# A change to a kernel

A Trainium2 kernel in raw Bass. Each change is traced through the code before it is run; then its result is given, and at the end why.

## The inputs

From the reference program:

~~~python
kernel_name = 'mk_sandwich_d1_jaxref_r8_4fcaf9'
~~~

The reference program's inputs, by name, type and shape:

~~~text
L0_attn_x: float32 [32, 256, 128]
L0_attn_in_proj_w: float32 [128, 512]
L0_attn_conv_w: float32 [256, 1, 3]
L0_attn_conv_b: float32 [256]
L0_attn_x_proj_w: float32 [256, 288]
L0_attn_dt_proj_w: float32 [256, 256]
L0_attn_dt_proj_b: float32 [256]
L0_attn_out_proj_w: float32 [256, 128]
L0_attn_A_log: float32 [256, 16]
L0_attn_D_param: float32 [256]
L0_ffn_gate_w: float32 [16, 128]
L0_ffn_Wg: float32 [16, 256, 128]
L0_ffn_Wu: float32 [16, 256, 128]
L0_ffn_Wd: float32 [16, 128, 256]
L0_ffn_Ws_g: float32 [256, 128]
L0_ffn_Ws_u: float32 [256, 128]
L0_ffn_Ws_d: float32 [128, 256]
~~~

## The kernel

This version passes the check below. Parts that the changes do not touch are left out, as marked.

~~~python
from contextlib import ExitStack
import numpy as np
import concourse.bass as bass
from concourse import mybir
F32 = mybir.dt.float32
BF16 = mybir.dt.bfloat16
ALU = mybir.AluOpType
ACT = mybir.ActivationFunctionType
AX = mybir.AxisListType
P = 128
EPS = 1e-5
LOG = "natural_log"
LOG_EXP = "natural_log_exp_and_others"
def build(nc, a, out):
    B, S, DM = a["x"].shape
    TOK = B * S
    TILES = TOK // P
    DI = a["w_z"].shape[1]
    H2 = DI // P
    NG = DI // 64
    NSP = 8
    PAIRS = B // 2
    N = 2 * S
    CH = N // P
    STEPS = H2 * 4
    ITEMS = 2 * STEPS
    SPI = 2
    x_v = a["x"].rearrange("b (c p) d -> p (b c) d", p=P)
    out_v = out.rearrange("b (c p) d -> p (b c) d", p=P)
    bc_rows = nc.dram_tensor("bc_rows", (2, 32, N), F32, kind="Internal").ap()
    with ExitStack() as top:
        def sb(name, shape, dt=F32, ctx=top):
            return ctx.enter_context(nc.sbuf_tensor(name, shape, dt))
        def sem(name, ctx=top):
            return ctx.enter_context(nc.semaphore(name))
        X = sb("X", [P, TILES, DM])
        ident = sb("ident", [P, P])
        stats = sb("stats", [P, TILES, 6])
        mv = sb("mv", [P, TILES, 2])
        lnv = sb("lnv", [P, TILES])
        rstd = sb("rstd", [P, TILES])
        eps = sb("eps", [P, 1])
        xhT = sb("xhT", [P, B, S + 2])
        O = xhT[:, :, 0:S].rearrange("p b (c d) -> p b c d", d=DM)
        x_back = [sem(f"x_back{i}") for i in range(2)]
        mamba(nc, a, X, xhT, O, ident, stats, mv, lnv, rstd, eps, x_v, bc_rows, x_back,
              dict(B=B, S=S, DM=DM, TILES=TILES, DI=DI, H2=H2, NG=NG, NSP=NSP, PAIRS=PAIRS, N=N,
                   CH=CH, STEPS=STEPS, ITEMS=ITEMS, SPI=SPI))
        experts(nc, a, X, O, xhT, ident, eps, out_v, x_back, dict(B=B, S=S, DM=DM, TILES=TILES))
def mamba(nc, a, X, xhT, O, ident, stats, mv, lnv, rstd, eps, x_v, bc_rows, x_back, k):
    B, S, DM, TILES, DI, H2, NG = (k[n] for n in ("B", "S", "DM", "TILES", "DI", "H2", "NG"))
# ... lines 52 to 58 stand in the diff
            return ctx.enter_context(nc.sbuf_tensor(name, shape, dt))
        def sem(name):
            return ctx.enter_context(nc.semaphore(name))
        w_z = sb("w_z", [P, DI])
        w_conv = sb("w_conv", [P, 3, DI])
        conv_b = sb("conv_b", [P, H2])
        w_delta = sb("w_delta", [P, 2, DI])
        w_bc = sb("w_bc", [P, 2, 32])
        dt_b = sb("dt_b", [P, H2])
        w_out = sb("w_out", [P, 2, DM])
        decay = sb("decay", [P, NG * NSP])
        dskip = sb("dskip", [P, H2])
        neg_ident = sb("neg_ident", [P, P])
        zeros = sb("zeros", [P, 2 * SPI, 1])
        skip_diag = sb("skip_diag", [P, H2, P])
        fold = sb("fold", [P, 64])
        uz = sb("uz", [P, 2, 4, N])
        dd = sb("dd", [P, 2, H2, N])
        delta, absx = dd[:, 0], dd[:, 1]
        relux = sb("relux", [P, H2, N])
        logx = sb("logx", [P, H2, N])
        dup = sb("dup", [P, 2, 2, H2, 2, N])
        bcf = sb("bcf", [32, N])
        b_dup = sb("b_dup", [P, 2, NSP, N])
        c_dup = X[:].rearrange("p (k t) d -> p k (t d)", k=2).rearrange("p k (s n) -> p k s n", s=NSP)
        states = sb("states", [P, RING, SPI, N])
        da = ctx.enter_context(nc.psum_tensor("da", [P, 3, SPI, N], F32))
        yp = ctx.enter_context(nc.psum_tensor("yp", [P, N], F32))
        mp = ctx.enter_context(nc.psum_tensor("mp", [P, N], F32))
        xh = dup[:, 1, 0].rearrange("p h g (c d) -> p (h g) c d", d=DM)
        w_xdT = dup[:, 1, 1, 0, 0, :].rearrange("p (k n) -> p k n", k=2)
        w_dt = dup[:, 1, 1, 0, 1, :].rearrange("p (k n) -> p k n", k=2)
        w_rest = dup[:, 1, 1, 1].rearrange("p g n -> p (g n)")
        w_u = w_rest[:, 0:DI]
# ... lines 93 to 95 left out
        QT, QP = TILES // 4, PAIRS // 4
# ... lines 97 to 102 left out
        id_zero = sem("id_zero")
        id_ready = sem("id_ready")
        pads_ready = sem("pads_ready")
        eps_ready = sem("eps_ready")
        exp_ready = sem("exp_ready")
        decay_ready = sem("decay_ready")
        wc_ready = sem("wc_ready")
        skip_ready = sem("skip_ready")
        wp_ready = sem("wp_ready")
        wd_ready = sem("wd_ready")
        stats_ready = sem("stats_ready")
        mv_ready = sem("mv_ready")
        ln_ready = sem("ln_ready")
        rstd_ready = sem("rstd_ready")
        xh_ready = sem("xh_ready")
        tp_ready = sem("tp_ready")
        tp_free = sem("tp_free")
        da_ready = sem("da_ready")
        dbu_ready = sem("dbu_ready")
        scan_done = sem("scan_done")
        hc_dve = sem("hc_dve")
        hc_pool = sem("hc_pool")
        sum_done = sem("sum_done")
        gate_done = sem("gate_done")
        mp_ready = sem("mp_ready")
        mp_free = sem("mp_free")
        silu_done = sem("silu_done")
        sp_exp = sem("sp_exp")
        sp_one = sem("sp_one")
        sp_log = sem("sp_log")
        sp_lost = sem("sp_lost")
        sp_sum = sem("sp_sum")
        zeros_set = sem("zeros_set")
        delta_ready = sem("delta_ready")
# ... lines 137 to 146 stand in the diff
            if is_at(n, 0):
                return 9 + stage - (stage > OUT)
            if is_at(n, PAIRS - 1):
                return 8 * n + 6
            return 8 * n + 8 + stage
        def over_pairs(eng, body):
            body(0, 0, 0, True, False)
            with eng.Fori(0, (PAIRS - 4) // 2) as j:
                body(2 * j + 1, 1, j, False, False)
                body(2 * j + 2, 0, j + 1, False, False)
            for n in range(PAIRS - 3, PAIRS):
                body(n, n % 2, n // 2, False, n == PAIRS - 1)
        def item(i):
            return i // 8, SPI * (i % 8 // 2), i % 2
        ON_POOL = (1, 4, 7, 10, 13)
        POOL_C = len(ON_POOL)
        DVE_C = ITEMS - POOL_C
        BUFFER = (0, 1, 2, 0, 1, 2, 0, 2, 0, 2, 0, 1, 2, 0, 1, 2)
        SOFT, SOFT_FIRST, BEFORE_SOFT, AFTER_SOFT = 1, 2, 4, 11
        def on_pool(i):
            return i in ON_POOL
        def pool_c(n, i):
            return POOL_C * n + sum(j <= i for j in ON_POOL)
        def dve_c(n, i):
            return DVE_C * n + i + 1 - sum(j <= i for j in ON_POOL)
        def user_before(i):
            j = i - 1
            while BUFFER[j % ITEMS] != BUFFER[i]:
                j -= 1
            return j
        def soft(m):
            return da[:, SOFT_FIRST if is_at(m, 0) else SOFT]
# ... lines 179 to 185 stand in the diff
                if not (isinstance(no, int) and no == 0):
                    pe.wait_ge(mp_free, no)
                u = uz[:, 1 - par, 2:4, :]
                if stage in (CONV0, CONV1):
                    h = stage - CONV0
                    for tap in range(3):
                        last = nc.tensor.matmul(mp[:].rearrange("p (b t) -> p b t", b=2),
                                                w_conv[:, tap, h * P:(h + 1) * P],
                                                xhT[:, bass.ds(2 * m, 2), tap:tap + S], start=(tap == 0), stop=(tap == 2))
                elif stage in (Z0, Z1):
                    h = stage - Z0
                    last = nc.tensor.matmul(mp[:].rearrange("p (b t) -> p b t", b=2),
                                            w_z[:, h * P:(h + 1) * P],
                                            xhT[:, bass.ds(2 * m, 2), 1:S + 1], start=True, stop=True)
                elif stage in (DELTA0, DELTA1):
                    h = stage - DELTA0
                    pe.wait_ge(silu_done, m + 1)
                    for c in range(2):
                        last = nc.tensor.matmul(mp[:], w_delta[:, c, h * P:(h + 1) * P], u[:, c, :],
                                                start=(c == 0), stop=(c == 1))
                elif stage == BC:
                    for c in range(2):
                        last = nc.tensor.matmul(mp[0:32, :], w_bc[:, c, :], u[:, c, :], start=(c == 0), stop=(c == 1))
                last.then_inc(mp_ready, 1)
            def output(m, par, no):
                pe.wait_ge(mp_free, no)
                pe.wait_ge(gate_done, 2 * m + 2)
                for c in range(CH):
                    for h in range(H2):
                        last = nc.tensor.matmul(mp[:, c * DM:(c + 1) * DM], uz[:, par, h, c * P:(c + 1) * P],
                                                w_out[:, h, :], start=(h == 0), stop=(h == 1))
                last.then_inc(mp_ready, 1)
            def sums(m, par, step):
                h, q = step // 4, step % 4
                if q == 0:
                    if not (is_at(m, 0) and h == 0):
                        pe.wait_ge(gate_done, 2 * m + h)
                    nc.tensor.matmul(yp[:], skip_diag[:, h, :], uz[:, 1 - par, 2 + h, :], start=True, stop=False,
                                     skip_group_check=True)
                pe.wait_ge(hc_dve, dve_c(m, 2 * step + 1))
                if on_pool(2 * step) or on_pool(2 * step + 1):
                    pe.wait_ge(hc_pool, pool_c(m, 2 * step + 1))
                for s in range(SPI):
                    for i in range(2):
                        last = nc.tensor.matmul(yp[64 * i:64 * i + 64, :], fold[:], states[:, (2 * step + i) % RING, s, :],
                                                start=False, stop=(q == 3 and s == SPI - 1), skip_group_check=True)
                last.then_inc(sum_done, 1)
            def softplus(m):
                pe.wait_ge(sp_lost, m + 1)
                for h in range(H2):
                    nc.tensor.matmul(soft(m)[:, h, :], neg_ident[:], logx[:, h, :], start=False, stop=False,
                                     skip_group_check=True)
                    last = nc.tensor.matmul(soft(m)[:, h, :], neg_ident[:], relux[:, h, :], start=False, stop=True,
                                            skip_group_check=True)
                last.then_inc(sp_sum, 1)
            def turn(q):
                for n in range(QP * q, QP * q + QP):
                    pe.wait_ge(xh_ready, CH * (n + 1))
                    if n >= 4:
                        pe.wait_ge(tp_free, n - 3)
                    for c in range(CH):
                        last = nc.tensor.transpose(tp[:, n % 4, c * P:(c + 1) * P], xh[:, n % 4, c, :], ident[:])
                    last.then_inc(tp_ready, 1)
            pe.wait_ge(id_ready, 1)
            turn(0)
            pe.wait_ge(w_loaded, SMALL)
            pe.wait_ge(wc_ready, 1)
            pe.wait_ge(pads_ready, 2)
            pe.wait_ge(tp_free, 1)
            project(CONV0, 0, 0, before(CONV0))
            project(CONV1, 0, 0, before(CONV1))
            for c in range(2):
                for r in range(2):
                    last = nc.tensor.matmul(wp[:, c, 0:DI], w_xdT[:, r, c * P:(c + 1) * P], w_dt[:, r, :],
                                            start=(r == 0), stop=(r == 1))
            last.then_inc(wp_ready, 1)
            pe.wait_ge(wd_ready, 1)
            project(DELTA0, 0, 0, before(DELTA0))
            project(DELTA1, 0, 0, before(DELTA1))
            project(BC, 0, 0, before(BC))
            pe.wait_ge(skip_ready, H2 + 2)
            softplus(0)
            turn(1)
            project(Z0, 0, 0, before(Z0))
            turn(2)
            project(Z1, 0, 0, before(Z1))
            turn(3)
            for no, stage in enumerate((CONV0, CONV1)):
                project(stage, 1, 1, len(BEFORE) + no)
# ... lines 275 to 284 stand in the diff
                            output(n - 1, 1 - par, no)
                    elif s in (CONV0, CONV1):
                        if not is_at(n, PAIRS - 2, PAIRS - 1):
# ... lines 288 to 297 stand in the diff
        @block.scalar
        def _(act):
            def free(n, i):
                if on_pool(i):
                    act.wait_ge(scan_done, ITEMS * n + i + 1)
                else:
                    act.wait_ge(hc_dve, dve_c(n, i))
            def decays(n, par, uses, first, last, i):
                h, s0, g = item(i)
                factors = da[:, BUFFER[i]]
                if i in (0, 8):
                    act.wait_ge(dup_in[par][i // 8], 64 * uses + 64)
                j = user_before(i)
                if not (first and j < 0):
                    if i == AFTER_SOFT and not last:
                        act.wait_ge(du_ready, n + 2)
                    elif j >= 0:
                        free(n, j)
                    else:
                        free(n - 1, j + ITEMS)
                if (first and j < 0) or i == AFTER_SOFT or not on_pool(j % ITEMS):
                    nc.scalar.activation(first_columns(factors), zeros[:], ACT.Copy)
                src = dup[:, par, 0, h, g, :].rearrange("p (b t) -> p b t", b=2)
                for s in range(SPI):
                    col = (2 * h + g) * NSP + s0 + s
                    ins = nc.scalar.activation(factors[:, s, :].rearrange("p (b t) -> p b t", b=2)[:, :, 1:S], src[:, :, 1:S],
                                               ACT.Exp, scale=decay[:, col:col + 1])
                ins.then_inc(da_ready, 1)
            def evacuate(stage, m, par, no):
                act.wait_ge(mp_ready, no + 1)
                if stage in (CONV0, CONV1):
                    h = stage - CONV0
                    last = nc.scalar.activation(uz[:, 1 - par, 2 + h, :], mp[:], ACT.Identity, bias=conv_b[:, h:h + 1])
                elif stage in (Z0, Z1):
                    last = nc.scalar.activation(uz[:, par, stage - Z0, :], mp[:], ACT.Copy)
                elif stage in (DELTA0, DELTA1):
                    h = stage - DELTA0
                    nc.scalar.activation(absx[:, h, :], mp[:], ACT.Abs, bias=dt_b[:, h:h + 1])
                    last = nc.scalar.activation(relux[:, h, :], mp[:], ACT.Relu, bias=dt_b[:, h:h + 1])
                elif stage == OUT:
                    last = nc.scalar.activation(O[:, bass.ds(2 * m, 2)], mp[:].rearrange("p (b c d) -> p b c d", b=2, d=DM),
                                                ACT.Copy)
                last.then_inc(mp_free, 1)
# ... lines 341 to 343 left out
            def log(m):
                if not is_at(m, 0):
# ... lines 346 to 350 left out
            def softplus(m):
                act.wait_ge(sp_sum, m + 1)
                nc.scalar.activation(delta, soft(m), ACT.Copy, scale=-1.0).then_inc(delta_ready, 1)
            def parts(m, par, uses, no):
                act.wait_ge(mp_ready, no + 1)
                if not is_at(m, 0):
                    act.wait_ge(rows_out[1 - par], 16 * (uses + par))
# ... lines 358 to 370 left out
            act.dma_start(conv_rows, a["conv_w"].unsqueeze(0).broadcast_to([P, 3, DI])).then_inc(conv_loaded, 16)
# ... lines 372 to 377 left out
            evacuate(CONV0, 0, 0, before(CONV0))
            evacuate(CONV1, 0, 0, before(CONV1))
# ... lines 380 to 383 left out
            nc.scalar.preload_act_table_set(LOG_EXP)
            inverse(1, QT, TILES)
            evacuate(DELTA0, 0, 0, before(DELTA0))
            evacuate(DELTA1, 0, 0, before(DELTA1))
            negative_exp(0, before(DELTA1))
            log(0)
            parts(0, 0, 0, before(BC))
            softplus(0)
            turned(1)
            evacuate(Z0, 0, 0, before(Z0))
            turned(2)
            evacuate(Z1, 0, 0, before(Z1))
            turned(3)
            evacuate(CONV0, 1, 1, len(BEFORE))
            act.wait_ge(tp_free, PAIRS)
            act.wait_ge(decay_ready, 2)
            act.wait_ge(zeros_set, 1)
            def body(n, par, uses, first, last):
                nxt = uses + par if not isinstance(n, int) else (n + 1) // 2
                for s in range(STEPS):
                    for i in (2 * s, 2 * s + 1):
                        decays(n, par, uses, first, last, i)
                        if i == 6 and not last:
                            log(n + 1)
                    no = place(n, s - 1)
                    if s == 0:
                        if last:
                            act.wait_ge(mp_free, 8 * n + 6)
                            nc.scalar.activation(uz[:, par, 0:2, :], uz[:, par, 0:2, :], ACT.Silu).then_inc(silu_done, 1)
                        else:
                            evacuate(CONV1, n + 1, 1 - par, 8 if first else 8 * n + 7)
                            act.wait_ge(mp_free, 9 if first else 8 * n + 8)
                            nc.scalar.activation(uz[:, par, :, :], uz[:, par, :, :], ACT.Silu).then_inc(silu_done, 1)
                        nc.scalar.preload_act_table_set(LOG_EXP)
# ... lines 418 to 430 stand in the diff
                            act.wait_ge(dup_in[par][1], 64 * uses + 64)
                        evacuate(s - 1, n + 1, 1 - par, no)
                        if s == DELTA1 + 1:
                            negative_exp(n + 1, no)
            over_pairs(act, body)
            evacuate(OUT, PAIRS - 1, (PAIRS - 1) % 2, 8 * (PAIRS - 1) + 7)
            act.wait_ge(mp_free, 8 * (PAIRS - 1) + 8)
        @block.gpsimd
# ... lines 439 to 446 stand in the diff
            nc.gpsimd.memset(ident[:], 0.0).then_inc(id_zero, 1)
            pool.wait_ge(id_zero, 1)
            nc.gpsimd.affine_select(out=ident[:], in_=ident[:], compare_op=ALU.not_equal, fill=1.0,
                                    base=0, pattern=[[-1, P]], channel_multiplier=1).then_inc(id_ready, 1)
            nc.gpsimd.memset(xhT[:, :, 0:1], 0.0).then_inc(pads_ready, 1)
            nc.gpsimd.memset(xhT[:, :, SP1 - 1:SP1], 0.0).then_inc(pads_ready, 1)
            nc.gpsimd.memset(zeros[:], 0.0).then_inc(zeros_set, 1)
            def body(n, par, uses, first, last):
                for i in range(ITEMS):
                    h, s0, g = item(i)
                    if i in (0, 8):
                        pool.wait_ge(dup_in[par][h], 64 * uses + 64)
                    if i == 0:
                        pool.wait_ge(b_in[par], 32 * uses + 32)
                    if i % 2 == 0 and not (first and i < RING):
                        pool.wait_ge(sum_done, STEPS * n + (i - RING) // 2 + 1)
                    nc.gpsimd.tensor_tensor(states[:, i % RING], b_dup[:, par, s0:s0 + SPI, :],
                                            dup[:, par, 1, h, g, :].unsqueeze(1).broadcast_to([P, SPI, N]),
                                            ALU.mult).then_inc(dbu_ready, 1)
                    if on_pool((i - LAG) % ITEMS):
                        if i >= LAG:
                            times_c(n, par, uses, i - LAG)
                        elif not first:
                            times_c(n - 1, 1 - par, 0, i - LAG + ITEMS)
            over_pairs(pool, body)
            for i in ON_POOL:
                if i >= ITEMS - LAG:
                    times_c(PAIRS - 1, (PAIRS - 1) % 2, 0, i)
        @block.vector
        def _(dve):
            def times_c(n, par, i):
                s0 = item(i)[1]
                dve.wait_ge(scan_done, ITEMS * n + i + 1)
                nc.vector.tensor_tensor(states[:, i % RING], da[:, BUFFER[i]], c_dup[:, par, s0:s0 + SPI, :], ALU.mult
# ... lines 481 to 488 left out
            def gate(n, par, h):
                dve.wait_ge(sum_done, STEPS * n + 4 * h + 4)
# ... lines 491 to 507 left out
            nc.vector.memset(eps[:], EPS).then_inc(eps_ready, 1)
            dve.wait_ge(x_in[0], 16)
            statistics(0, QT)
            dve.wait_ge(w_loaded, SMALL)
            nc.vector.tensor_scalar(decay[:], decay[:], 60.0, None, ALU.min).then_inc(decay_ready, 1)
            dve.wait_ge(conv_loaded, 16)
            nc.vector.tensor_tensor(w_conv[:], conv_rows, w_u.unsqueeze(1).broadcast_to([P, 3, DI]), ALU.mult
                                    ).then_inc(wc_ready, 1)
            dve.wait_ge(id_ready, 1)
            for h in range(H2):
                nc.vector.tensor_scalar(skip_diag[:, h, :], ident[:], dskip[:, h:h + 1], None, ALU.mult).then_inc(skip_ready, 1)
            nc.vector.tensor_scalar(neg_ident[:], ident[:], -1.0, None, ALU.mult).then_inc(skip_ready, 1)
            nc.vector.tensor_tensor(fold[:], ident[:, 0:64], ident[:, 64:P], ALU.add).then_inc(skip_ready, 1)
            dve.wait_ge(rstd_ready, 1)
            norm(0)
            dve.wait_ge(exp_ready, 1)
            nc.vector.tensor_scalar(decay[:], decay[:], -1.0, None, ALU.mult).then_inc(decay_ready, 1)
            for i in range(1, 4):
                dve.wait_ge(x_in[i], 16)
                statistics(i * QT, (i + 1) * QT)
            dve.wait_ge(rstd_ready, 2)
            norm(1)
            lost(0)
            inputs(0, 0)
            norm(2)
            norm(3)
            def body(n, par, uses, first, last):
                for i in range(ITEMS):
                    ring, factors = states[:, i % RING], da[:, BUFFER[i]]
                    dve.wait_ge(da_ready, ITEMS * n + i + 1)
                    dve.wait_ge(dbu_ready, ITEMS * n + i + 1)
                    to = ring if on_pool(i) else factors
                    nc.vector.tensor_tensor_scan(to.rearrange("p s t -> p (s t)"), factors.rearrange("p s t -> p (s t)"),
                                                 ring.rearrange("p s t -> p (s t)"),
# ... lines 542 to 549 stand in the diff
                        gate(n - 1, 1 - par, 1)
                    if i == 6 and not last:
                        lost(n + 1)
                    if i == 9 and not last:
                        inputs(n + 1, 1 - par)
                    if i == 11:
                        gate(n, par, 0)
            over_pairs(dve, body)
            times_c(PAIRS - 1, (PAIRS - 1) % 2, ITEMS - 1)
            gate(PAIRS - 1, (PAIRS - 1) % 2, 1)
            dve.wait_ge(gate_done, 2 * PAIRS)
        @block.sync
# ... lines 562 to 570 stand in the diff
                        for sh in range(2):
# ... lines 572 to 585 stand in the diff
                    sp.wait_ge(xh_ready, TILES // 2 * (m + 1))
# ... lines 587 to 593 stand in the diff
                    sp.wait_ge(w_loaded, SMALL)
                sp.dma_start(X[:, i * QT:(i + 1) * QT, :], x_v[:, i * QT:(i + 1) * QT, :]).then_inc(x_in[i], 16)
            spread(0, 0, 0)
            spread(1, 1, 0)
            with sp.Fori(0, (PAIRS - 2) // 2) as j:
                spread(2 * j + 2, 0, j + 1)
                spread(2 * j + 3, 1, j + 1)
# ... lines 601 to 607 stand in the diff
                sp.wait_ge(hc_pool, POOL_C * (PAIRS - 1 + i))
                sp.dma_start(X[:, half, :], x_v[:, half, :]).then_inc(x_back[i], 16)
def experts(nc, a, X, O, xhT, ident, eps, out_v, x_back, k):
    B, S, DM, TILES = (k[n] for n in ("B", "S", "DM", "TILES"))
    E, F = a["wgT"].shape[1:]
    CAP = int(S * 2.0 / E)
    FH = F // P
    PAIRS, N, CH = B // 2, 2 * S, 2 * S // P
    GB = P // E
    GROUPS = B // GB
    SLOTS = E * CAP
    EG = SLOTS // P
    Y = O
    with ExitStack() as ctx:
        def sb(name, shape, dt=F32, c=ctx):
            return c.enter_context(nc.sbuf_tensor(name, shape, dt))
        def ps(name, shape, c):
            return c.enter_context(nc.psum_tensor(name, shape, F32))
        def sems(c, *names):
            return [c.enter_context(nc.semaphore(n)) for n in names]
        mvf = sb("mvf", [P, TILES, 2])
        rstdf = sb("rstdf", [P, TILES])
        gate_wT = sb("gate_wT", [P, E])
        wsgT = sb("wsgT", [P, F])
        wsuT = sb("wsuT", [P, F])
        wsdT = sb("wsdT", [P, FH, DM])
        mask_e = sb("mask_e", [P, E])
        mask_b = sb("mask_b", [P, GB])
        pick_b = sb("pick_b", [P, GB, P], BF16)
        row_t = sb("row_t", [P, S])
        col_t = sb("col_t", [P, 2])
        idx_x = sb("idx_x", [P, GROUPS, SLOTS], BF16)
        slot_i = sb("slot_i", [P, EG, GROUPS, GB])
        slot_w = sb("slot_w", [P, EG, GROUPS, GB])
        def normed(dve, dst, t):
            return nc.vector.tensor_scalar(dst, X[:, bass.ds(t, 1), :], mvf[:, bass.ds(t, 1), 0], rstdf[:, bass.ds(t, 1)],
                                           ALU.subtract, ALU.mult)
        with ExitStack() as c:
            G4 = 4
            GP, GT = PAIRS // G4, TILES // G4
# ... lines 648 to 655 left out
            hT = sb("hT", [P, GP, N], c=c)
            gl = sb("gl", [P, FH, N], c=c)
            hs = sb("hs", [P, FH, N], c=c)
            tp, lp, yp = ps("tp3", [P, N], c), ps("lp3", [P, N], c), ps("yp3", [P, N], c)
            gp, up = ps("gp", [P, FH, N], c), ps("up", [P, FH, N], c)
# ... lines 661 to 671 left out
            me = mask_e[:].unsqueeze(2).broadcast_to([P, E, CAP])
# ... lines 673 to 686 left out
                with eng.Fori(0, G4 - 2) as j:
                    body(j + 1)
            LAST = range(PAIRS - GP, PAIRS)
            @block.sync
            def _(sp):
                for tile, name in ((gate_wT, "gate_wT"), (wsgT, "wsgT"), (wsuT, "wsuT"), (wsdT, "wsdT")):
                    sp.dma_start(tile[:], a[name]).then_inc(wf_loaded, 16)
            @block.gpsimd
            def _(pool):
                nc.gpsimd.memset(mask_e[:], 0.0).then_inc(ones_set, 1)
                nc.gpsimd.memset(mask_b[:], 1.0).then_inc(ones_set, 1)
                nc.gpsimd.iota(i_t[:], pattern=[[1, S]], base=0, channel_multiplier=0).then_inc(iota_ready, 1)
                nc.gpsimd.iota(i_p[:], pattern=[[P, 2]], base=0, channel_multiplier=1).then_inc(iota_ready, 1)
                pool.wait_ge(ones_set, 2)
                nc.gpsimd.affine_select(out=mask_b[:], in_=mask_b[:], compare_op=ALU.is_ge, fill=0.0, base=0,
                                        pattern=[[-E, GB]], channel_multiplier=1).then_inc(masks_ready, 1)
                pool.wait_ge(masks_ready, 1)
                nc.gpsimd.affine_select(out=mask_b[:], in_=mask_b[:], compare_op=ALU.is_ge, fill=0.0, base=E - 1,
                                        pattern=[[E, GB]], channel_multiplier=-1).then_inc(masks_ready, 1)
                for n in range(GB):
                    if n:
                        pool.wait_ge(masks_ready, n + 2)
                    nc.gpsimd.affine_select(out=mask_e[:], in_=mask_e[:], compare_op=ALU.not_equal, fill=1.0,
                                            base=-E * n, pattern=[[-1, E]], channel_multiplier=1).then_inc(masks_ready, 1)
                for half in range(2):
                    pool.wait_ge(x_back[half], 16)
                    with pool.Fori(half * PAIRS // 2, (half + 1) * PAIRS // 2) as n:
                        pool.wait_ge(on_ready, CH * n + CH)
                        gx = X[:, bass.ds(CH * n, CH), :].rearrange("p (b c) d -> p b c d", c=2)
                        nc.gpsimd.tensor_tensor(gx, gx, O[:, bass.ds(2 * n, 2)], ALU.add).then_inc(x_ready, 1)
                for g in range(GROUPS):
                    pool.wait_ge(found, GROUPS * (CAP // 8 - 1) + g + 1)
                    nc.gpsimd.tensor_tensor(w_x[:, g].rearrange("p (e c) -> p e c", e=E), me,
                                            best[:, g].unsqueeze(1).broadcast_to([P, E, CAP]), ALU.mult).then_inc(w_expanded, 1)
# ... lines 721 to 726 stand in the diff
                    act.wait_ge(l_ready, g + 1)
                    nc.scalar.activation(r[:, bass.ds(g * GT, GT)], lno[:, l, bass.ds(g * GT, GT)], ACT.Exp,
                                         scale=-0.5).then_inc(r_ready, 1)
                def inverse_o(g):
                    inverse(g, mvo, rstdo, 0, mo_ready, lo_ready, ro_ready)
                def inverse_x(g):
                    inverse(g, mvf, rstdf, 1, mx_ready, lx_ready, rx_ready)
                def turned(n, i):
                    act.wait_ge(tp_ready, n + 1)
                    if not is_at(n, 0, 1, 2, 3):
                        act.wait_ge(up_ready, FH * (n - 3))
                    nc.scalar.activation(hT[:, i, :], tp[:], ACT.Copy).then_inc(hT_ready, 1)
                def gelus(n):
                    for h in range(FH):
                        act.wait_ge(gp_ready, FH * n + h + 1)
                        if not is_at(n, 0):
                            act.wait_ge(hs_ready, FH * (n - 1) + h + 1)
                        nc.scalar.activation(gl[:, h], gp[:, h], ACT.Gelu).then_inc(gl_ready, 1)
                def evacuate(n):
                    act.wait_ge(yp_ready, n + 1)
                    nc.scalar.activation(Y[:, bass.ds(2 * n, 2)], yp[:].rearrange("p (b c d) -> p b c d", b=2, d=DM),
                                         ACT.Copy).then_inc(yp_free, 1)
                def body(g):
                    for i in range(GP):
                        n = GP * g + i
                        gelus(n)
                        if i == 1:
                            inverse_o(g + 1)
                        if i < 3:
                            turned(n + 1, i + 1)
                            evacuate(n)
                        else:
                            inverse_x(g + 1)
# ... lines 760 to 774 left out
                act.wait_ge(yp_free, PAIRS)
            @block.vector
            def _(dve):
# ... lines 778 to 802 left out
                def norm(n, par):
                    if not is_at(n, 0, 1):
# ... lines 805 to 812 left out
                def products(n):
                    if not is_at(n, 0):
# ... lines 815 to 819 left out
                def body(g):
                    for i in range(GP):
# ... lines 822 to 828 left out
                        elif i == 1:
                            norm_o(g + 1)
                        elif i == 2:
# ... lines 832 to 842 left out
                nc.vector.tensor_copy(pick_b[:], mask_b[:].unsqueeze(2).broadcast_to([P, GB, P])).then_inc(copied, 1)
# ... lines 844 to 854 left out
                dve.wait_ge(lp_free, PAIRS)
# ... lines 856 to 858 left out
                nc.vector.tensor_tensor(L[:], L[:], top[:].unsqueeze(2).broadcast_to(wide), ALU.subtract).then_inc(soft, 1)
# ... lines 860 to 867 left out
                for h in range(2):
                    nc.vector.tensor_tensor(scores[:, h], lv[:, h], dv[:, h].unsqueeze(2).broadcast_to([P, B, E]),
# ... lines 870 to 889 left out
                for g in range(GROUPS):
                    nc.vector.tensor_tensor(idx_x[:, g].rearrange("p (e c) -> p e c", e=E), me,
                                            best_f[:, g].unsqueeze(1).broadcast_to([P, E, CAP]), ALU.mult).then_inc(expanded, 1)
# ... lines 893 to 898 left out
            def _(pe):
                def turn(n, par):
                    pe.wait_ge(xf_ready, n + 1)
                    if not is_at(n, 0):
# ... lines 903 to 906 left out
                def logits(n, k):
                    pe.wait_ge(hT_ready, n + 1)
                    if not is_at(n, 0):
# ... lines 910 to 914 left out
                def gate_up(n, k):
                    for h in range(FH):
                        if not is_at(n, 0):
# ... lines 918 to 923 left out
                def down(n):
                    pe.wait_ge(hs_ready, FH * n + FH)
                    if not is_at(n, 0):
# ... lines 927 to 972 left out
        def load_weights(sp, n, par):
            for tile, name in zip(weights, ("wgT", "wuT", "wdT")):
                sp.dma_start(tile[:, par], a[name][:, bass.ds(n, 1)]).then_inc(w_in[par], 16)
# ... lines 976 to 980 left out
def by_two(eng, count, body, tail=1):
    body(0, 0)
    with eng.Fori(0, (count - tail) // 2) as j:
        body(2 * j + 1, 1)
        body(2 * j + 2, 0)
    for n in range(count - tail, count):
        body(n, n % 2)
def is_at(n, *values):
    return isinstance(n, int) and n in values
def gather(nc, XG, normed, idx_x, pick_b, col_t, load_weights, k):
    E, B, CAP = XG.shape[1:]
    SLOTS, GB, DM = E * CAP, pick_b.shape[1], k["DM"]
    with ExitStack() as c:
# ... lines 994 to 1007 left out
        def _(sp):
            load_weights(sp, 0, 0)
            load_weights(sp, 1, 1)
        @block.tensor
        def _(pe):
            def indices(n, par, g, b):
                if not is_at(n, 0, 1):
# ... lines 1015 to 1017 left out
            def take(n, par):
                if not is_at(n, 0, 1):
# ... lines 1020 to 1043 left out
        def _(act):
            def index_copy(n, par):
                act.wait_ge(ip_ready, n + 1)
                if not is_at(n, 0, 1):
# ... lines 1048 to 1052 left out
            def middle(n, par):
                act.wait_ge(rest_ready, n + 1)
                if not is_at(n, 0, 1):
                    act.wait_ge(xp_ready, n - 1)
                nc.scalar.activation(x_lo[:, par:par + 1, 0], xt[:, bass.ds(n, 1)], ACT.Copy).then_inc(mid_ready, 1)
            def body(n, par):
                if not is_at(n, B - 2, B - 1):
                    index_copy(n + 2, par)
                    middle(n + 2, par)
                if not is_at(n, B - 4, B - 3, B - 2, B - 1):
# ... lines 1063 to 1075 left out
        def _(dve):
# ... lines 1077 to 1079 left out
            def body(n, par):
                dve.wait_ge(ib_ready, n + 1)
                if not is_at(n, 0, 1):
# ... lines 1083 to 1086 left out
                if not is_at(n, B - 4, B - 3, B - 2, B - 1):
# ... lines 1088 to 1092 left out
        def _(pool):
# ... lines 1094 to 1100 left out
            def body(n, par):
                if not is_at(n, B - 2, B - 1):
                    low(n + 2, par)
                if not is_at(n, B - 4, B - 3, B - 2, B - 1):
# ... lines 1105 to 1112 left out
def run_experts(nc, XG, XO, first_out, weights, w_in, load_weights):
    E, B, CAP = XG.shape[1:]
# ... lines 1115 to 1118 left out
    DM = wd.shape[3]
    BT = P // CAP
    EP = P // CAP
    with ExitStack() as c:
# ... lines 1123 to 1132 left out
        def _(sp):
            with sp.Fori(0, E // 2 - 1) as j:
                for par in range(2):
                    n = 2 * j + 2 + par
                    sp.wait_ge(dp_ready, 2 * n - 2)
                    load_weights(sp, n, par)
        @block.tensor
        def _(pe):
            def up_gate(n, par, chunk):
                k = 2 * n + chunk
                for h in range(FH):
                    if not is_at(k, 0):
# ... lines 1145 to 1148 left out
            def down(n, par, chunk):
                k = 2 * n + chunk
                pe.wait_ge(hx_ready, FH * k + FH)
                if not is_at(k, 0, 1):
# ... lines 1153 to 1158 left out
            def expert(n, par, uses, last=False):
                up_gate(n, par, 1)
                down(n, par, 0)
                if not last:
                    pe.wait_ge(w_in[1 - par], 48 * uses + 48)
# ... lines 1164 to 1171 left out
            expert(E - 1, 1, 0, last=True)
        @block.scalar
        def _(act):
            def gelus(k):
                for h in range(FH):
                    act.wait_ge(gp_ready, FH * k + h + 1)
                    if not is_at(k, 0):
                        act.wait_ge(hx_ready, FH * (k - 1) + h + 1)
                    nc.scalar.activation(gl[:, h], gp[:, h], ACT.Gelu).then_inc(gl_ready, 1)
            def put_away(n, e, chunk, dst):
                act.wait_ge(dp_ready, 2 * n + chunk + 1)
                for b in range(BT):
                    to = dst[CAP * e:CAP * e + CAP, :, CB * chunk:CB * chunk + CB, :].rearrange(
# ... lines 1185 to 1187 left out
            def group(g, dst):
                for e in range(EP):
                    n = EP * g + e
                    gelus(2 * n + 1)
                    put_away(n, e, 0, dst)
                    if not is_at(n, E - 1):
                        gelus(2 * n + 2)
                    put_away(n, e, 1, dst)
# ... lines 1196 to 1202 left out
        def _(dve):
            def body(k, par):
                for h in range(FH):
                    dve.wait_ge(gl_ready, FH * k + h + 1)
                    dve.wait_ge(up_ready, FH * k + h + 1)
                    if not is_at(k, 0, 1):
# ... lines 1209 to 1212 left out
def scatter(nc, X, Y, made, row_t, slot_i, slot_w, eps, out_v, k):
    S, DM, TILES = k["S"], k["DM"], k["TILES"]
    B, EG = k["B"], len(made)
# ... lines 1216 to 1221 left out
    with ExitStack() as c:
# ... lines 1223 to 1229 left out
        yp = c.enter_context(nc.psum_tensor("yss", [P, 2, 512], F32))
# ... lines 1231 to 1236 left out
        def _(pe):
            def body(n, par):
                pe.wait_ge(put_dve, n + 1)
                pe.wait_ge(put_act, n + 1)
                if not is_at(n, 0, 1):
# ... lines 1242 to 1249 left out
        def _(act):
            def places(n, par):
# ... lines 1252 to 1254 left out
                if not is_at(n, 0, 1):
# ... lines 1256 to 1261 left out
            nc.scalar.preload_act_table_set(LOG)
# ... lines 1263 to 1278 left out
        def _(dve):
            def places(n, par):
                if not is_at(n, 0, 1):
# ... lines 1282 to 1286 left out
            def body(n, par):
# ... lines 1288 to 1291 left out
                if not is_at(n, B - 1, B - 2):
# ... lines 1293 to 1334 left out
        def _(sp):
            with sp.Fori(0, G4) as g:
                sp.wait_ge(x_dve, g + 1)
                sp.wait_ge(x_pool, g + 1)
                tiles = bass.ds(2 * GB * g, 2 * GB)
                sp.dma_start(out_v[:, tiles, :], X[:, tiles, :]).then_inc(stored, 16)
            sp.wait_ge(stored, 16 * G4)
# ... lines 1342 to 1355 left out
def lay_out(inputs):
    i = {n.removeprefix("L0_"): np.asarray(v) for n, v in inputs.items()}
    DI, E, F, D = i["attn_out_proj_w"].shape[0], *i["ffn_Wg"].shape
    def rows(w):
# ... lines 1360 to 1362 left out
    return {
# ... lines 1364 to 1368 left out
        "w_xdT": rows(wx[:, 0:DI].T),
        "w_dt": rows(i["attn_dt_proj_w"]),
        "w_bc": rows(bc),
        "dt_b": np.ascontiguousarray(i["attn_dt_proj_b"].reshape(-1, P).T),
        "w_out": rows(i["attn_out_proj_w"]),
# ... lines 1374 to 1383 left out
~~~

## The check

Each version is built for the chip and then run in the instruction-level simulator with its race detector on. The run must end, and the outputs must be finite and agree with the reference within bounds. A version can fail by a data race, a semaphore race, a deadlock, NaN or inf, wrong values, a read of memory that it has not written, or a refusal by the build. The simulator fills memory that was never written with NaN and refuses most reads of bytes that still belong to an earlier tile. The race detector takes semaphore waits and drains, with what follows from them, as order. Queue order serves between TensorE's matmuls and transposes, except in the row-tile case below; on another engine it does not order a compute instruction's write after an earlier compute instruction's read, whatever the distance. It also counts as data races, when nothing orders them, two engines on one PSUM bank and 32-partition quadrant, reads included; two matmuls from different row tiles of one tiling mode into one bank and quadrant; and two Pool instructions in which different Q7 cores both read or both write the same 16 partitions, the cores being counted from each operand's start partition. A wait on an engine's compute instruction covers its earlier compute instructions. Most reads of SBUF or PSUM bytes last written under another tensor's name are refused, padding included.

## Change 1, to the kernel above

~~~diff
--- before.py
+++ after.py
@@ -52,7 +52,7 @@
     NSP, PAIRS, N, CH, STEPS, ITEMS, SPI = (
         k[n] for n in ("NSP", "PAIRS", "N", "CH", "STEPS", "ITEMS", "SPI"))
     RING = 8
-    LAG = 4
+    LAG = 2
     SP1 = S + 2
     with ExitStack() as ctx:
         def sb(name, shape, dt=F32):
@@ -137,10 +137,10 @@
         du_ready = sem("du_ready")
         rows_out = [sem(f"rows_out{i}") for i in range(2)]
         b_in = [sem(f"b_in{i}") for i in range(2)]
-        c_in = [sem(f"c_in{i}") for i in range(2)]
+        c_in = [[sem(f"c_in{i}{half}") for half in range(2)] for i in range(2)]
         dup_in = [[sem(f"dup_in{i}{h}") for h in range(H2)] for i in range(2)]
         block = ctx.enter_context(nc.Block())
-        DELTA0, DELTA1, OUT, BC, Z0, Z1, CONV0, CONV1 = range(8)
+        DELTA0, DELTA1, BC, OUT, Z0, Z1, CONV0, CONV1 = range(8)
         BEFORE = (CONV0, CONV1, DELTA0, DELTA1, BC, Z0, Z1)
         before = BEFORE.index
         def place(n, stage):
@@ -179,7 +179,7 @@
         def first_columns(v):
             return v.rearrange("p h (b t) -> p (h b) t", b=2)[:, :, 0:1]
         def rows_count(m):
-            return before(BC) + 1 if is_at(m, 0) else 8 * m + 4
+            return before(BC) + 1 if is_at(m, 0) else place(0, BC) + 1 if is_at(m, 1) else 8 * m + BC + 1
         @block.tensor
         def _(pe):
             def project(stage, m, par, no):
@@ -275,10 +275,8 @@
             pe.wait_ge(tp_free, PAIRS)
             def body(n, par, uses, first, last):
                 for s in range(STEPS):
-                    if s == 0 and not first:
-                        sums(n - 1, 1 - par, STEPS - 1)
-                    if s in (1, 2):
-                        sums(n, par, s - 1)
+                    if s == 3 and not last:
+                        softplus(n + 1)
                     no = place(n, s)
                     if s == OUT:
                         if not first:
@@ -288,10 +286,10 @@
                             project(s, n + 2, par, no)
                     elif not last:
                         project(s, n + 1, 1 - par, no)
-                    if s > 2:
+                    if s:
                         sums(n, par, s - 1)
-                    if s == 3 and not last:
-                        softplus(n + 1)
+                    elif not first:
+                        sums(n - 1, 1 - par, STEPS - 1)
             over_pairs(pe, body)
             sums(PAIRS - 1, (PAIRS - 1) % 2, STEPS - 1)
             output(PAIRS - 1, (PAIRS - 1) % 2, 8 * (PAIRS - 1) + 7)
@@ -418,13 +416,14 @@
                     elif s == OUT + 1:
                         if not first:
                             evacuate(OUT, n - 1, 1 - par, no)
+                        if not last:
+                            softplus(n + 1)
                     elif s == CONV0 + 1:
                         if not is_at(n, PAIRS - 2, PAIRS - 1):
                             evacuate(CONV0, n + 2, par, no)
                     elif last:
                         pass
                     elif s == BC + 1:
-                        softplus(n + 1)
                         parts(n + 1, 1 - par, nxt, no)
                     else:
                         if s == DELTA0 + 1:
@@ -439,8 +438,8 @@
         def _(pool):
             def times_c(n, par, uses, i):
                 s0 = item(i)[1]
-                if i == ON_POOL[0]:
-                    pool.wait_ge(c_in[par], 32 * uses + 32)
+                if i in (1, 4):
+                    pool.wait_ge(c_in[par][i // 4], 32 * uses + 32)
                 pool.wait_ge(scan_done, ITEMS * n + i + 1)
                 nc.gpsimd.tensor_tensor(states[:, i % RING], states[:, i % RING], c_dup[:, par, s0:s0 + SPI, :], ALU.mult
                                         ).then_inc(hc_pool, 1)
@@ -542,8 +541,8 @@
                                                  0.0, ALU.mult, ALU.add).then_inc(scan_done, 1)
                     if i == 0 and not first:
                         times_c(n - 1, 1 - par, ITEMS - 1)
-                    if i == 1:
-                        dve.wait_ge(c_in[par], 32 * uses + 32)
+                    if i in (1, 5):
+                        dve.wait_ge(c_in[par][i // 5], 32 * uses + 32)
                     if i and not on_pool(i - 1):
                         times_c(n, par, i - 1)
                     if i == 3 and not first:
@@ -562,9 +561,11 @@
         def _(sp):
             def spread(m, par, uses):
                 rows = bc_rows[par].rearrange("(k s) n -> k s n", k=4)
-                def broadcast(dst, first, arrived):
+                def broadcast(dst, first, states, arrived):
+                    count = states.stop - states.start
                     for sh in range(2):
-                        sp.dma_start(dst[64 * sh:64 * sh + 64], rows[first + sh].unsqueeze(0).broadcast_to([64, NSP, N])
+                        sp.dma_start(dst[64 * sh:64 * sh + 64, states],
+                                     rows[first + sh, states].unsqueeze(0).broadcast_to([64, count, N])
                                      ).then_inc(arrived, 16)
                 def channels(h):
                     for g in range(2):
@@ -572,14 +573,12 @@
                             sp.dma_start(dup[64 * sh:64 * sh + 64, par, :, h, g, :],
                                          dd[64 * g:64 * g + 64, :, h]).then_inc(dup_in[par][h], 16)
                 if not is_at(m, 0, 1):
-                    sp.wait_ge(b_in[par], 32 * uses)
-                    sp.wait_ge(c_in[par], 32 * uses)
                     sp.wait_ge(dbu_ready, ITEMS * m - ITEMS)
                     sp.wait_ge(da_ready, ITEMS * m - ITEMS)
                 sp.wait_ge(mp_free, rows_count(m))
                 sp.dma_start(bc_rows[par], bcf[:]).then_inc(rows_out[par], 16)
                 sp.wait_ge(rows_out[par], 16 * uses + 16)
-                broadcast(b_dup[:, par], 2, b_in[par])
+                broadcast(b_dup[:, par], 2, slice(0, NSP), b_in[par])
                 sp.wait_ge(du_ready, m + 1)
                 channels(0)
                 if is_at(m, 0, 1):
@@ -587,7 +586,8 @@
                 else:
                     sp.wait_ge(hc_pool, POOL_C * (m - 1))
                     sp.wait_ge(hc_dve, DVE_C * m - DVE_C)
-                broadcast(c_dup[:, par], 0, c_in[par])
+                for half in range(2):
+                    broadcast(c_dup[:, par], 0, slice(half * NSP // 2, (half + 1) * NSP // 2), c_in[par][half])
                 channels(1)
             for i in range(4):
                 if i == 1:
@@ -601,7 +601,8 @@
             for i in range(2):
                 sp.wait_ge(rows_out[i], 16 * PAIRS // 2)
                 sp.wait_ge(b_in[i], 32 * PAIRS // 2)
-                sp.wait_ge(c_in[i], 32 * PAIRS // 2)
+                for half in range(2):
+                    sp.wait_ge(c_in[i][half], 32 * PAIRS // 2)
             for i in range(2):
                 half = slice(i * TILES // 2, (i + 1) * TILES // 2)
                 sp.wait_ge(hc_dve, DVE_C * (PAIRS - 1 + i))
@@ -721,6 +722,7 @@
             @block.scalar
             def _(act):
                 def inverse(g, mvt, r, l, ready, l_ready, r_ready):
+                    nc.scalar.preload_act_table_set(LOG_EXP)
                     act.wait_ge(ready, 2 * g + 2)
                     nc.scalar.activation(lno[:, l, bass.ds(g * GT, GT)], mvt[:, bass.ds(g * GT, GT), 1], ACT.Ln,
                                          scale=1.0 / P, bias=eps[:, 0:1]).then_inc(l_ready, 1)
~~~

### Trace

1. Hunks in order.
- `LAG` goes 4 to 2: when Pool multiplies by C in the `states` ring.
- `c_in` becomes four semaphores, [parity][half]. BC and OUT swap, so BC=2, OUT=3; this touches `place`, `mp_ready` and `mp_free`.
- `rows_count` is rewritten.
- PE body: `softplus(n+1)` leads step 3, and `sums` always follows the step's projection.
- ACT body: `softplus` moves to the OUT+1 arm; `parts` stays at BC+1.
- Pool and DVE `times_c`: waits per half.
- SP `spread`: C broadcast in halves of four states; the waits on `b_in` and `c_in` at its head are gone.
- SP tail: waits on every half.
- Experts `inverse`: a table preload.

2. Numbering of `mp`. The prologue uses 0..6, then CONV0 and CONV1 of pair 1 use 7 and 8. Pair 0: `9 + stage - (stage > OUT)` gives DELTA0 9, DELTA1 10, BC 11, no OUT, Z0 12, Z1 13, CONV 14 and 15. Pair 1 starts at 16: BC 18, OUT 19, Z0 20, CONV1 23. Pair PAIRS-2 ends with Z1 at 8(PAIRS-2)+13 = 8·PAIRS-3, and the last pair's OUT is 8(PAIRS-1)+6 = 8·PAIRS-2. No gap or repeat. ACT takes `place(n, s - 1)`: s=3 is BC, s=4 is OUT, and s=1,2,5,6 fall to the `else`, where `evacuate(s - 1, ...)` names DELTA0, DELTA1, Z0, Z1.

3. `rows_count`. m=0: 5. m=1: `place(0, BC) + 1` = 12, BC being 11. m=2: 16+2+1 = 19, BC being 18. In the loop m is an expression, `is_at` is false, and 8m+3 holds. SP reads `bcf` only after that evacuation.

4. Can PE stall now that `sums(n-1, 7)` follows the projection of DELTA0 at s=0? The projection needs `silu_done` n+2 and `mp_free` 8n+8, both from ACT step 0. That step needs decays of items 0 and 1: buffer 0 last used by item 13 (`scan_done`), buffer 1 by item 14 (`hc_dve`, made at DVE i=15 of n-1). Item 15's dbu needed only `sum_done` 8(n-1)+4. Nothing there needs `sums(n-1, 7)`. Users of that sum are the gate at DVE i=3 and Pool's dbu of item 6 (8n + (6-8)//2 + 1 = 8n), both later.

5. Steps 1 and 2. Project DELTA1 needs DELTA0's evacuation after decays 2 and 3, which need `hc_dve` of items 15 (DVE i=0) and 0 (DVE i=1). `sums(n, 0)` needs `gate_done` 2n from DVE i=3, which has da 3 by then, and `sum_done` 8n from PE s=0. Decays 4 and 5 need scan 1 and `times_c(2)`, at DVE i=3. BC's projection follows the DELTA1 evacuation. No cycle.

6. Step 3: softplus now stands before `output(n-1)` and `sums(n, 2)`. Does `sp_lost` depend on either? `lost(n + 1)` runs at DVE i=6, which needs da 6 (buffer 0, `hc_dve` of item 3) and dbu 6 (`sum_done` 8n). ACT issues `log(n+1)` right after decay 6. Decay 7 needs `times_c(5)`, placed before `lost`. None needs `sums(n, 2)`: the dbu of item 12 is the first to want 8n+3. The waits inside `log` and `lost` are left out, but both calls keep their places. Then `output` waits for `mp_free` 8n+11, from ACT's `parts` at s=3, and `gate_done` 2n.

7. Steps 4 to 7. ACT s=4: decays 8 and 9 need `hc_dve` of item 6 and scan 7; dbu 8 wants `sum_done` 8n+1, given at PE s=1. OUT is evacuated, then `softplus` waits for `sp_sum` n+2, issued before OUT on PE. `inputs` at DVE i=9 gets `delta_ready`, and item 11 gets `du_ready`. `sums(n, 3)` at s=4 serves `gate(n, 0)` at i=11. `sums(n, 4)` waits for that gate, behind Z1, which needs ACT's s=5 only. The rest chains the same way; the last pair skips projections and softplus but keeps OUT at 8n+6.

8. `uz` reuse. OUT at s=3 still precedes Z0 at s=4, and Z0's evacuation waits on Z0's `mp_ready`, so the old gated z has been read. CONV0 for n+2 (s=6) overwrites u(n), half 0, last read by `sums(n, 0)` at s=1 on PE, covered by CONV0's `mp_ready`. CONV1 comes after `sums(n, 4)`. Each CONV output is safe.

9. Pool with LAG 2. Pool items 1, 4, 7, 10, 13 are multiplied at i = 3, 6, 9, 12, 15. The wrapped cases would be items 14 and 15, neither on Pool, so the `uses=0` path and the tail loop issue nothing. dbu 8 wants `sums(n, 0)`, whose Pool part was done at i=3; dbu 12 wants item 4, done at i=6; the next pair's item 4 wants item 13, done at i=15. Pool waits on scan i-2 after issuing dbu i, so the scan has its operand. All Pool operands start at partition 0, so the Q7 cores split alike.

10. Halves of C. `item(i)` gives s0 = 0,0,2,2,4,4,6,6. Pool: item 1 waits half 0 (1//4), item 4 half 1; items 7 and 13 follow both. DVE: half 0 at i=1 before item 0; half 1 at i=5, before item 5 at i=6; item 4 is Pool's. Every read is covered. The DMA shapes are dst [64,4,N] against `rows[first + sh, states]` [4,N] broadcast to 64; B keeps all eight. Two DMAs per half give 32, matching `32 * uses + 32`.

11. Removed SP waits: may `bc_rows[par]` be overwritten while pair m-2's C broadcast still reads it? SP now waits only `dbu_ready` and `da_ready` at 16m-16 first. That count includes dbu 15 of pair m-2, which Pool issues after its waits on `b_in` (i=0), `c_in[par][0]` (i=3) and `c_in[par][1]` (i=6). All those broadcasts had therefore landed. This also orders B's rewrite.

12. Semaphore race on `c_in`? The next increments come after `hc_pool` 5(m-1) and `hc_dve` 11(m-1), and both engines passed their waits before those products. `b_in`: after Pool's own wait, through `dbu_ready`. The tail waits on all four halves before X is reloaded. Closed.

13. `bcf` and `delta`. `parts(n+1)` still waits for `rows_out` of pair n. `softplus` writes `delta` after the waits on both `dup_in` halves of pair n (i=0 and s=1), so `channels` has read it. The soft bank, buffer 1, is untouched between item 4 and item 11.

14. The preload in `inverse` names the set which the Trainium skill says holds both exp and ln; the mamba body uses the same call inside its loop. The eps bias and the waits stay. It touches no buffer; Gelu's later load is the builder's as before.

15. Forecast: no fault follows from the printed lines. The riskiest place is the overwrite of `bc_rows[par]` without SP's own `c_in` wait; `if i in (1, 4): pool.wait_ge(c_in[par][i // 4], ...)`, standing ahead of the later dbu increments that SP counts, closes it. Left-out waits in `log` and `lost` are a small remaining risk.

Verdict before the run: it passes the check (chance of passing: 88 in 100).

### Result

The version passed the check.

## Why change 1 passed

A near version failed with a semaphore race:

~~~text
SemaphoreRace: Pool (I-1656) waits for semaphore $147 c_in0 >= 32, which can be met by SP (I-2880) (incremented it to 16), SP (I-2881) (incremented it to 32) and also by SP (I-2882) (incremented it to 48), SP (I-2883) (incremented it to 64): on hardware the wait may pass after either.
~~~

From that version to this one:

~~~diff
--- before.py
+++ after.py
@@ -138,5 +138,5 @@
         rows_out = [sem(f"rows_out{i}") for i in range(2)]
         b_in = [sem(f"b_in{i}") for i in range(2)]
-        c_in = [sem(f"c_in{i}") for i in range(2)]
+        c_in = [[sem(f"c_in{i}{half}") for half in range(2)] for i in range(2)]
         dup_in = [[sem(f"dup_in{i}{h}") for h in range(H2)] for i in range(2)]
         block = ctx.enter_context(nc.Block())
@@ -440,5 +440,5 @@
                 s0 = item(i)[1]
                 if i in (1, 4):
-                    pool.wait_ge(c_in[par], 64 * uses + (32 if i == 1 else 64))
+                    pool.wait_ge(c_in[par][i // 4], 32 * uses + 32)
                 pool.wait_ge(scan_done, ITEMS * n + i + 1)
                 nc.gpsimd.tensor_tensor(states[:, i % RING], states[:, i % RING], c_dup[:, par, s0:s0 + SPI, :], ALU.mult
@@ -543,5 +543,5 @@
                         times_c(n - 1, 1 - par, ITEMS - 1)
                     if i in (1, 5):
-                        dve.wait_ge(c_in[par], 64 * uses + (32 if i == 1 else 64))
+                        dve.wait_ge(c_in[par][i // 5], 32 * uses + 32)
                     if i and not on_pool(i - 1):
                         times_c(n, par, i - 1)
@@ -574,6 +574,4 @@
                                          dd[64 * g:64 * g + 64, :, h]).then_inc(dup_in[par][h], 16)
                 if not is_at(m, 0, 1):
-                    sp.wait_ge(b_in[par], 32 * uses)
-                    sp.wait_ge(c_in[par], 64 * uses)
                     sp.wait_ge(dbu_ready, ITEMS * m - ITEMS)
                     sp.wait_ge(da_ready, ITEMS * m - ITEMS)
@@ -590,5 +588,5 @@
                     sp.wait_ge(hc_dve, DVE_C * m - DVE_C)
                 for half in range(2):
-                    broadcast(c_dup[:, par], 0, slice(half * NSP // 2, (half + 1) * NSP // 2), c_in[par])
+                    broadcast(c_dup[:, par], 0, slice(half * NSP // 2, (half + 1) * NSP // 2), c_in[par][half])
                 channels(1)
             for i in range(4):
@@ -604,5 +602,6 @@
                 sp.wait_ge(rows_out[i], 16 * PAIRS // 2)
                 sp.wait_ge(b_in[i], 32 * PAIRS // 2)
-                sp.wait_ge(c_in[i], 64 * PAIRS // 2)
+                for half in range(2):
+                    sp.wait_ge(c_in[i][half], 32 * PAIRS // 2)
             for i in range(2):
                 half = slice(i * TILES // 2, (i + 1) * TILES // 2)
~~~

The place that could most easily have broken is the split C broadcast. `for half in range(2):` issues four DMAs into `c_dup` with no wait between them, two per half, while consumers want the first half alone.

In the near version all four raised one `c_in[par]`. Pool's wait for 32 was meant for the first two (likely I-2880 and I-2881). I-2882 and I-2883, likely the second half, could be in flight too, so the message says their increments can meet the wait as well.

The rule comes from the message, and the Trainium skill's DMA page agrees: two DMAs in flight on one semaphore can fill each other's count before the earlier data has landed. Item 1 could then multiply by C rows not yet written.

Here `c_in = [[sem(f"c_in{i}{half}") for half in range(2)] for i in range(2)]` gives each half its own count. `32 * uses + 32` is then the total of every increment issued so far, two DMAs of 16 per use. Pool takes `c_in[par][i // 4]` at items 1 and 4, DVE `c_in[par][i // 5]` at 1 and 5. The next increments wait for `hc_pool` and `hc_dve`, so later uses cannot mix in. The kernel before the change was safe with one semaphore because its waits took the total of both whole-C DMAs.

On a chip. No chip run of this version is shown, and a pass in the simulator leaves that open.

The trace in hindsight. The forecast was right. Step 10 decided it: four states per half, `Two DMAs per half give 32, matching`, with item 4 on Pool and item 5 on DVE as first readers of half 1. Step 12 closed the mixing of later uses through `hc_pool` 5(m-1) and `hc_dve` 11(m-1). Neither step said that the two halves of one use would collide on a shared semaphore, and step 15 named the `bc_rows` overwrite as riskiest instead. Steps 6 and 15 leaned on left-out lines in `log` and `lost`. The pass settles that doubt for the simulator's check only, along with step 4 to 7's question of a stall from the moved `sums` and `softplus`.

To carry over. When a DMA transfer is split so that consumers can start on its first part, check that each increment on its semaphore that a wait does not count is ordered after the wait or after the increments that the wait counts. Without such an order, a partial count over a shared semaphore does not show which part has landed.
